# A change to a kernel

A Trainium2 kernel in Tile for eight cores. Each change is traced through the code before it is run; then its result is given, and at the end why.

## The inputs

From the reference program:

~~~python
kernel_name = 'mk_hybrid_d1_jaxref_r8_0824bc'
~~~

The reference program's inputs, by name, type and shape, before any split over the cores:

~~~text
L0_attn_a_x: bfloat16 [1, 1024, 512]
L0_attn_a_wq: bfloat16 [512, 512]
L0_attn_a_wk: bfloat16 [512, 512]
L0_attn_a_wv: bfloat16 [512, 512]
L0_attn_a_wo: bfloat16 [512, 512]
L0_attn_b_Wq: bfloat16 [4096, 512]
L0_attn_b_Wk: bfloat16 [1024, 512]
L0_attn_b_Wv: bfloat16 [1024, 512]
L0_attn_b_Wo: bfloat16 [512, 4096]
L0_attn_b_q_norm_w: bfloat16 [128]
L0_attn_b_k_norm_w: bfloat16 [128]
L0_ffn_W_base: bfloat16 [512, 512]
L0_ffn_b_base: bfloat16 [512]
L0_ffn_W_router: bfloat16 [8, 512]
L0_ffn_lora_A: bfloat16 [8, 16, 512]
L0_ffn_lora_B: bfloat16 [8, 512, 16]
~~~

## The kernel

This version passes the check below.

~~~python
import math
import ml_dtypes
import numpy as np
import concourse.bass as bass
from concourse import mybir
BF = mybir.dt.bfloat16
F32 = mybir.dt.float32
AF = mybir.ActivationFunctionType
AX = mybir.AxisListType
OP = mybir.AluOpType
G8 = [list(range(8))]
ALL = ("core_a", "core_b", "hbm")
NEG = -1e30
def input_shard_spec():
    return {
        "L0_attn_a_wq": (ALL, None),
        "L0_attn_a_wk": (ALL, None),
        "L0_attn_a_wv": (ALL, None),
        "L0_attn_b_Wq": (ALL, None),
        "L0_attn_b_Wk": (ALL, None),
        "L0_attn_b_Wv": (ALL, None),
        "L0_attn_b_Wo": (None, ALL),
    }
def _tables():
    t = np.arange(1024, dtype=np.float64).reshape(8, 128).T
    trig = np.concatenate([np.cos(t), np.sin(t)], axis=1).astype(np.float32)
    u = np.arange(1024)[None, :] - 896 - np.arange(128)[:, None]
    rel = np.where(u <= 0, -u.astype(np.float32), np.float32(-NEG)).astype(np.float32)
    d = np.arange(1024)[None, :] - np.arange(128)[:, None]
    relk = np.where(d >= 0, -d.astype(np.float32), np.float32(NEG)).astype(np.float32)
    start = 2 ** (-(2 ** (-(math.log2(32) - 3))))
    sl = np.array([start * start**i for i in range(32)], dtype=np.float32)
    slopes = np.broadcast_to(sl.reshape(8, 1, 4), (8, 128, 4)).copy()
    i = np.arange(128)
    mask_q = np.where(i[None, :] <= i[:, None], 0.0, NEG).astype(np.float32)
    bsel = np.zeros((128, 240), dtype=np.float32)
    bsel[i, 112 + i % 16] = 1.0
    packed = np.concatenate([np.eye(128, dtype=np.float32), mask_q, mask_q.T, (i[:, None] <= i[None, :]).astype(np.float32), bsel], axis=1).astype(ml_dtypes.bfloat16)
    return trig, rel, relk, slopes, packed
def kernel(tc, ins, outs):
    nc = tc.nc
    out = outs[0]
    trig_np, rel_np, relk_np, slopes_np, packed_np = _tables()
    trig_d = nc.inline_tensor(trig_np, name="trig")
    rel_d = nc.inline_tensor(rel_np, name="rel")
    relk_d = nc.inline_tensor(relk_np, name="relk")
    slopes_d = nc.inline_tensor(slopes_np, name="slopes")
    packed_d = nc.inline_tensor(packed_np, name="packed")
    from contextlib import ExitStack
    with ExitStack() as es:
        es.enter_context(tc.manual_schedule(engines={mybir.EngineType.SP}))
        cst = es.enter_context(tc.sbuf_pool(name="cst", bufs=1))
        wrk = es.enter_context(tc.sbuf_pool(name="wrk", bufs=2))
        phase = {}
        def open_psum(name, nbig, nmid, nmisc):
            if phase:
                phase["es"].close()
            phase["es"] = ExitStack()
            phase["ps"] = phase["es"].enter_context(tc.psum_pool(name=name, bufs=1))
            phase["n"] = (nbig, nmid, nmisc)
            phase["id"] = name
            es.push(lambda *a, e=phase["es"]: e.close() if phase.get("es") is e else None)
        def big():
            return phase["ps"].tile([128, 1024], F32, name="big" + phase["id"], tag="big", bufs=phase["n"][0])
        def mid(shape, dt):
            return phase["ps"].tile(shape, dt, name="mid" + phase["id"], tag="mid", bufs=phase["n"][1])
        def misc(shape, dt):
            return phase["ps"].tile(shape, dt, name="misc" + phase["id"], tag="misc", bufs=phase["n"][2])
        open_psum("pa", 1, 3, 3)
        x_in = ins["L0_attn_a_x"][0]
        xn = cst.tile([128, 8, 512], BF, name="xn")
        packb = cst.tile([128, 752], BF, name="packb")
        wqk = cst.tile([128, 512], BF, name="wqk")
        wv = cst.tile([64, 512], BF, name="wv")
        trig = cst.tile([128, 2, 8], F32, name="trig_s")
        nc.sync.dma_start(out=xn[:, 0, :], in_=x_in[0:128])
        nc.scalar.dma_start(out=packb[:, 0:512], in_=packed_d[:, 0:512])
        nc.sync.dma_start(out=wqk[0:64], in_=ins["L0_attn_a_wq"][:, :])
        nc.scalar.dma_start(out=wqk[64:128], in_=ins["L0_attn_a_wk"][:, :])
        nc.sync.dma_start(out=wv[:], in_=ins["L0_attn_a_wv"][:, :])
        nc.scalar.dma_start(out=trig[:].rearrange("p a b -> p (a b)"), in_=trig_d[:, :])
        nc.sync.dma_start(out=xn[:, 1, :], in_=x_in[128:256])
        nc.sync.dma_start(out=xn[:, 2:4, :], in_=x_in[256:512].rearrange("(j p) c -> p j c", p=128))
        nc.sync.dma_start(out=xn[:, 4:8, :], in_=x_in[512:1024].rearrange("(j p) c -> p j c", p=128))
        xT = cst.tile([128, 4, 1024], BF, name="xT")
        for c in range(4):
            nc.sync.dma_start_transpose(out=xT[:, c, 512:1024], in_=x_in[512:1024, 128 * c:128 * c + 128])
        def weight_T(name, src, rows=512):
            t = cst.tile([128, 4, rows], BF, name=name)
            for c in range(4):
                nc.sync.dma_start_transpose(out=t[:, c, :], in_=src[:, 128 * c:128 * c + 128])
            return t
        relk = cst.tile([128, 1024], F32, name="relk_s")
        nc.sync.dma_start(out=relk[:], in_=relk_d[:, :])
        pid = nc.sync.partition_id()
        slope = cst.tile([128, 4], F32, name="slope")
        nc.sync.dma_start(out=slope[:], in_=slopes_d[bass.ds(pid, 1), :, :].rearrange("o p f -> (o p) f"))
        woT = weight_T("woT", ins["L0_attn_a_wo"])
        wbT = weight_T("wbT", ins["L0_ffn_W_base"])
        wqT = weight_T("wqT", ins["L0_attn_b_Wq"])
        wobT = weight_T("wobT", ins["L0_attn_b_Wo"])
        nc.sync.dma_start(out=packb[:, 512:752], in_=packed_d[:, 512:752])
        la_n = cst.tile([128, 512], BF, name="la_n")
        nc.sync.dma_start(out=la_n[:], in_=ins["L0_ffn_lora_A"][:, :, :].rearrange("e r d -> (e r) d"))
        wr_n = cst.tile([8, 512], BF, name="wr_n")
        nc.sync.dma_start(out=wr_n[:], in_=ins["L0_ffn_W_router"][:, :])
        lb_n = cst.tile([128, 8, 4, 16], BF, name="lb_n")
        nc.sync.dma_start(out=lb_n[:].rearrange("p e a r -> p (e a) r"), in_=ins["L0_ffn_lora_B"][:, :, :].rearrange("e (a p) r -> p (e a) r", p=128))
        wkv_n = cst.tile([128, 2, 512], BF, name="wkv_n")
        nc.sync.dma_start(out=wkv_n[:, 0, :], in_=ins["L0_attn_b_Wk"][:, :])
        nc.sync.dma_start(out=wkv_n[:, 1, :], in_=ins["L0_attn_b_Wv"][:, :])
        bb = cst.tile([1, 512], BF, name="bb")
        nc.sync.dma_start(out=bb[:], in_=ins["L0_ffn_b_base"][:].unsqueeze(0))
        nw = cst.tile([128, 2], BF, name="nw")
        nc.sync.dma_start(out=nw[:, 0:1], in_=ins["L0_attn_b_q_norm_w"][:].unsqueeze(1))
        nc.sync.dma_start(out=nw[:, 1:2], in_=ins["L0_attn_b_k_norm_w"][:].unsqueeze(1))
        rel = cst.tile([128, 1024], F32, name="rel_s")
        nc.sync.dma_start(out=rel[:], in_=rel_d[:, :])
        XR = cst.tile([128, 512], BF, name="XR")
        x_rows = x_in.rearrange("(j r p) f -> r j p f", j=8, r=8)[bass.ds(pid, 1)]
        for j in range(8):
            nc.sync.dma_start(out=XR[16 * j:16 * j + 16], in_=x_rows[0, j])
        ident = packb[:, 0:128]
        mask_q = packb[:, 128:256]
        mask_k = packb[:, 256:384]
        tri = packb[:, 384:512]
        bsel = packb[:, 512:752]
        mhalf = cst.tile([128, 8], F32, name="mhalf")
        nc.vector.memset(mhalf[:], -0.5)
        phalf = cst.tile([128, 4], F32, name="phalf")
        nc.vector.memset(phalf[:], 0.5)
        ones = cst.tile([128, 128], BF, name="ones")
        nc.vector.memset(ones[:], 1.0)
        wsc = cst.tile([128, 1], F32, name="wsc")
        nc.vector.memset(wsc[0:64], 0.25)
        nc.vector.memset(wsc[64:128], 1.0)
        mask_k4 = cst.tile([128, 4, 128], BF, name="mask_k4")
        stage = cst.tile([128, 8, 640], BF, name="stage")
        vaug = cst.tile([128, 8, 4, 17], BF, name="vaug")
        qst = stage[:].rearrange("p j (h x) -> p j h x", x=160)
        kst = stage[:, :, 512:640].rearrange("p j (h x) -> p j h x", x=32)
        nc.vector.memset(stage[:, 0:5, :], 0.0)
        nc.vector.memset(kst[:, 0:5, :, 16], 1.0)
        nc.gpsimd.memset(stage[:, 5:8, :], 0.0)
        nc.gpsimd.memset(kst[:, 5:8, :, 16], 1.0)
        nc.gpsimd.memset(vaug[:], 1.0)
        def evict(dst, src, eng):
            if eng == "a":
                nc.scalar.copy(dst, src)
            else:
                nc.vector.tensor_copy(dst, src)
        def transpose4(dst, src_of, eng, rows=128, n=4):
            pt = misc([128, n, 128], BF)
            for i in range(n):
                nc.tensor.transpose(pt[:, i, 0:rows], src_of(i), ident[0:rows, 0:rows])
            evict(dst, pt[:, :, 0:rows], eng)
        def merge_lists(*lists):
            items = []
            for n, (steps, lo, hi) in enumerate(lists):
                for i, f in enumerate(steps):
                    items.append((lo + (hi - lo) * (i + 0.5) / len(steps), n, i, f))
            items.sort(key=lambda e: e[:3])
            return [e[3] for e in items]
        def run(steps):
            for f in steps:
                f()
        wsum = cst.tile([128, 2], F32, name="wsum")
        wscr = cst.tile([64, 512], BF, name="wscr")
        wng = cst.tile([128, 2], F32, name="wng")
        wqk_c = cst.tile([128, 512], BF, name="wqk_c")
        wv_c = cst.tile([64, 512], BF, name="wv_c")
        wqkvT = cst.tile([128, 4, 192], BF, name="wqkvT")
        FAST = 4
        rst = cst.tile([128, 8], F32, name="rst")
        cs8 = cst.tile([128, 8, 2], F32, name="cs8")
        KT = cst.tile([128, 1024], BF, name="KT")
        Qz = cst.tile([128, 8, 4, 128], BF, name="Qz")
        sums_a = cst.tile([128, 8, 4], F32, name="sums_a")
        Oa = cst.tile([128, 8, 64], BF, name="Oa")
        R1 = cst.tile([128, 8, 64], BF, name="R1")
        ve8 = cst.tile([128, 8], F32, name="ve8")
        def stats(j):
            st = wrk.tile([128, 6], F32, name="bnst", tag="bnst")
            mv = wrk.tile([128, 2], F32, name="bnmv", tag="bnmv")
            nc.vector.bn_stats(st[:], xn[:, j, :])
            nc.vector.bn_aggr(mv[:], st[:])
            nc.vector.tensor_scalar(ve8[:, j:j + 1], mv[:, 1:2], 1e-5, None, OP.add)
        def rstds(j0, j1):
            nc.gpsimd.tensor_tensor(rst[:, j0:j1], ve8[:, j0:j1], mhalf[:, 0:j1 - j0], OP.pow)
            return nc.vector.tensor_mul(cs8[:, j0:j1, :].rearrange("p j i -> p i j"), trig[:, :, j0:j1], rst[:, j0:j1].unsqueeze(1).to_broadcast([128, 2, j1 - j0]))
        def xpose(j, eng):
            transpose4(xT[:, :, 128 * j:128 * j + 128], lambda i: xn[:, j, 128 * i:128 * i + 128], eng)
        proj_act = [None]
        def proj(j):
            pq = misc([128, 192], F32)
            for c in range(4):
                nc.tensor.matmul(pq[:], lhsT=xT[:, c, 128 * j:128 * j + 128], rhs=wqkvT[:, c, :], start=c == 0, stop=c == 3)
            A = wrk.tile([128, 8, 8, 2], F32, name="ropeA", tag="ropeA", bufs=3)
            B = wrk.tile([128, 8, 8, 2], F32, name="ropeB", tag="ropeB", bufs=3)
            nc.scalar.activation(A[:].rearrange("p a b c -> p (a b c)"), pq[:, 0:128], AF.Copy, scale=cs8[:, j, 0:1])
            nc.scalar.activation(B[:].rearrange("p a b c -> p (a b c)"), pq[:, 0:128], AF.Copy, scale=cs8[:, j, 1:2])
            proj_act[0] = nc.scalar.activation(vaug[:, j, :, 0:16], pq[:, 128:192].rearrange("p (h d) -> p h d", h=4), AF.Copy, scale=rst[:, j:j + 1])
            for g, dst in ((4, kst), (0, qst)):
                eng = nc.vector if g and j > 4 else nc.gpsimd
                eng.tensor_tensor(dst[:, j, :, 0:8], A[:, g:g + 4, :, 0], B[:, g:g + 4, :, 1], OP.subtract)
                eng.tensor_tensor(dst[:, j, :, 8:16], A[:, g:g + 4, :, 1], B[:, g:g + 4, :, 0], OP.add)
        def flip_k(j):
            pt = misc([128, 128], BF)
            nc.tensor.transpose(pt[:], stage[:, j, 512:640], ident)
            nc.vector.tensor_copy(KT[:, 128 * j:128 * j + 128], pt[:])
        def flip_q(j):
            pt = misc([128, 4, 128], BF)
            for h in range(4):
                nc.tensor.transpose(pt[:, h, :], stage[:, j, 128 * h:128 * h + 128], ident)
            nc.vector.tensor_copy(Qz[:, j], pt[:])
        n2q = cst.tile([128, 4, 4], F32, name="n2q")
        n2k = cst.tile([128, 8, 4], F32, name="n2k")
        k2 = cst.tile([128, 4], BF, name="k2")
        km = cst.tile([4, 1], F32, name="km")
        dg = cst.tile([4, 4], F32, name="dg")
        onesf = cst.tile([4, 128], F32, name="onesf")
        nc.vector.memset(onesf[:], 1.0)
        c2 = cst.tile([128, 4, 4], F32, name="c2")
        cb = cst.tile([128, 4, 4], F32, name="cb")
        def norms_k(j0, j1):
            n = j1 - j0
            sq = wrk.tile([128, n, 4, 16], BF, name="sqk", tag="sqk")
            nc.vector.tensor_tensor(sq[:], kst[:, j0:j1, :, 0:16], kst[:, j0:j1, :, 0:16], OP.mult)
            nc.vector.reduce_sum(n2k[:, j0:j1, :], sq[:], axis=AX.X)
        def norms_q(j):
            sq = wrk.tile([128, 4, 16], BF, name="sqq", tag="sqq")
            nc.vector.tensor_tensor(sq[:], qst[:, j, :, 0:16], qst[:, j, :, 0:16], OP.mult)
            nc.vector.reduce_sum(n2q[:, j - 4, :], sq[:], axis=AX.X)
            nc.vector.tensor_scalar(n2q[:, j - 4, :], n2q[:, j - 4, :], 1e-12, None, OP.add)
            pool_last[0] = nc.gpsimd.tensor_tensor(c2[:, j - 4, :], n2q[:, j - 4, :], phalf[:], OP.pow)
        def kmax():
            nc.vector.reduce_max(k2[:], n2k[:].rearrange("p j h -> p h j"), axis=AX.X)
            pt = misc([4, 128], BF)
            nc.tensor.transpose(pt[:], k2[:], ident)
            nc.vector.reduce_max(km[:], pt[:], axis=AX.X)
            nc.vector.tensor_scalar(km[:], km[:], 1.0404, 1e-12, OP.mult, OP.add)
            pool_last[0] = nc.gpsimd.tensor_tensor(kmr[:], km[:], phalf[0:4, 0:1], OP.pow)
        sc3 = cst.tile([128, 3, 4, 4], F32, name="sc3")
        smx = cst.tile([128, 4, 4], F32, name="smx")
        def samples_a():
            for n, kk in enumerate((kst[:, 4:8, :, 0:16], kst[:, 0:1, :, 0:16].to_broadcast([128, 4, 4, 16]), kst[:, 1:2, :, 0:16].to_broadcast([128, 4, 4, 16]))):
                sq = wrk.tile([128, 4, 4, 16], BF, name="sqs", tag="sqs", bufs=2)
                nc.vector.tensor_tensor(sq[:], qst[:, 4:8, :, 0:16], kk, OP.mult)
                nc.vector.reduce_sum(sc3[:, n], sq[:], axis=AX.X)
            nc.vector.tensor_tensor(smx[:], sc3[:, 0], sc3[:, 1], OP.max)
            nc.vector.tensor_tensor(smx[:], smx[:], sc3[:, 2], OP.max)
        pool_last = [None]
        kmr = cst.tile([4, 1], F32, name="kmr")
        def bound_a():
            nc.vector.tensor_scalar(dg[:], ident[0:4, 0:4], kmr[:], None, OP.mult)
            kb = misc([128, 4], F32)
            nc.tensor.matmul(kb[:], lhsT=onesf[:], rhs=dg[:], start=True, stop=True)
            nc.vector.tensor_tensor(cb[:], c2[:], kb[:].unsqueeze(1).to_broadcast([128, 4, 4]), OP.mult)
            nc.vector.tensor_scalar(qst[:, 4:8, :, 16], cb[:], -1.0, 74.0, OP.mult, OP.add)
        def max_pass_a(j):
            n = (j + 1) * 128
            steps = []
            def pair(hp):
                S = big()
                for i in range(2):
                    nc.tensor.matmul(S[:, 512 * i:512 * i + n], lhsT=Qz[:, j, hp + i, :], rhs=KT[:, 0:n], start=True, stop=True)
                    nc.tensor.matmul(S[:, 512 * i + n - 128:512 * i + n], lhsT=ident, rhs=mask_q, start=False, stop=True, skip_group_check=True)
                nc.vector.reduce_max(qst[:, j, hp:hp + 2, 16], S[:].rearrange("p (a b) -> p a b", a=2)[:, :, 0:n], axis=AX.X, negate=True)
            def single(h):
                S = big()
                nc.tensor.matmul(S[:, 512:n], lhsT=Qz[:, j, h, :], rhs=KT[:, 512:n], start=True, stop=True)
                nc.tensor.matmul(S[:, n - 128:n], lhsT=ident, rhs=mask_q, start=False, stop=True, skip_group_check=True)
                nc.tensor.matmul(S[:, 0:512], lhsT=Qz[:, j, h, :], rhs=KT[:, 0:512], start=True, stop=True)
                nc.vector.reduce_max(qst[:, j, h, 16:17], S[:, 0:n], axis=AX.X, negate=True)
            if j < 4:
                steps += [lambda: pair(0), lambda: pair(2)]
            else:
                steps += [(lambda h=h: single(h)) for h in range(4)]
            steps.append(lambda: flip_q(j))
            return steps
        last_act = [None]
        last_pe = [None]
        last_dve = [None]
        def exp_pass_a(j, exact):
            box = {}
            def group(kb):
                if "PT" not in box:
                    box["PT"] = wrk.tile([128, 8, 4, 128], BF, name="PTa", tag="PT")
                PT = box["PT"]
                S = mid([128, 4, 128], F32)
                last_pe[0] = nc.tensor.matmul(S[:].rearrange("p a b -> p (a b)"), lhsT=KT[:, 128 * kb:128 * kb + 128], rhs=Qz[:, j].rearrange("p a b -> p (a b)"), start=True, stop=True)
                if kb == j and exact:
                    nc.tensor.matmul(S[:].rearrange("p a b -> p (a b)"), lhsT=ident, rhs=mask_k4[:].rearrange("p a b -> p (a b)"), start=False, stop=True, skip_group_check=True)
                last_act[0] = nc.scalar.activation(PT[:, kb], S[:], AF.Exp)
                if kb == j and not exact:
                    last_dve[0] = nc.vector.scalar_tensor_tensor(PT[:, kb], PT[:, kb], 3e38, tri.unsqueeze(1).to_broadcast([128, 4, 128]), OP.min, OP.mult)
            def pv(hs):
                if hs[0] == 0:
                    box["O"] = misc([128, 4, 17], F32)
                O = box["O"]
                for h in hs:
                    for kb in range(j + 1):
                        nc.tensor.matmul(O[:, h, :], lhsT=box["PT"][:, kb, h, :], rhs=vaug[:, kb, h, :], start=kb == 0, stop=kb == j)
            def norm():
                O = box["O"]
                nc.vector.tensor_scalar(sums_a[:, j, :], O[:, :, 16], 1e-37, None, OP.max)
                rec = wrk.tile([128, 4], F32, name="reca", tag="reca")
                nc.vector.reciprocal(rec[:], sums_a[:, j, :])
                nc.vector.tensor_mul(Oa[:, j, :].rearrange("p (h d) -> p h d", h=4), O[:, :, 0:16], rec[:].unsqueeze(2).to_broadcast([128, 4, 16]))
            order = [j] + list(range(j))
            return [(lambda kb=kb: group(kb)) for kb in order], [lambda: pv([0, 1]), lambda: pv([2, 3]), norm]
        stats(0)
        c0 = rstds(0, 1)
        xpose(0, "a")
        nc.vector.reduce_sum(wsum[:, 0:1], wqk[:], axis=AX.X)
        nc.scalar.activation(wscr[:], wv[:], AF.Copy, accum_out=wsum[0:64, 1:2])
        nc.vector.tensor_scalar(wng[:, 0:1], wsum[:, 0:1], -1.0 / 512, None, OP.mult)
        wc = nc.vector.tensor_scalar(wqk_c[:], wqk[:], wng[:, 0:1], wsc[:], OP.add, OP.mult)
        transpose4(wqkvT[:, :, 0:128], lambda i: wqk_c[:, 128 * i:128 * i + 128], "v")
        nc.vector.tensor_scalar(wng[0:64, 1:2], wsum[0:64, 1:2], -1.0 / 512, None, OP.mult)
        wvc = nc.vector.tensor_scalar(wv_c[:], wv[:], wng[0:64, 1:2], None, OP.add)
        transpose4(wqkvT[:, :, 128:192], lambda i: wv_c[:, 128 * i:128 * i + 128], "v", rows=64)
        with tc.issue_after(wvc.ins):
            stats(1)
            stats(2)
        nc.gpsimd.tensor_copy(mask_k4[:], mask_k.unsqueeze(1).to_broadcast([128, 4, 128]))
        c1 = rstds(1, 3)
        xpose(1, "a")
        proj(0)
        xpose(2, "a")
        proj(1)
        with tc.issue_after(c1.ins):
            stats(3)
            stats(4)
        c2_ = rstds(3, 5)
        with tc.issue_after(c1.ins):
            xpose(3, "v")
        flip_k(0)
        flip_q(0)
        proj(2)
        with tc.issue_after(c2_.ins):
            stats(5)
            stats(6)
            stats(7)
        rstds(5, 8)
        xs = {}
        tl = {}
        for j in range(8):
            xs[j], tl[j] = exp_pass_a(j, j < FAST)
        m = [max_pass_a(j) for j in range(4)]
        proj(3)
        flip_k(1)
        proj(4)
        m[0][0]()
        m[0][1]()
        flip_k(2)
        proj(5)
        flip_q(0)
        flip_q(1)
        proj(6)
        flip_k(3)
        norms_k(0, 4)
        xs[0][0]()
        norms_q(4)
        proj(7)
        flip_k(4)
        flip_k(5)
        norms_q(5)
        flip_k(6)
        flip_k(7)
        norms_k(4, 8)
        kmax()
        with tc.issue_after(pool_last[0].ins):
            norms_q(6)
            norms_q(7)
        decay = cst.tile([128, 8, 4, 128], BF, name="decay")
        def make_decay(h):
            nc.scalar.activation(decay[:, :, h, :], relk[:].rearrange("p (a b) -> p a b", a=8), AF.Exp, scale=slope[:, h:h + 1])
        with tc.issue_after(proj_act[0].ins):
            for h in range(4):
                make_decay(h)
        m[1][0]()
        m[1][1]()
        flip_q(2)
        bound_a()
        samples_a()
        flip_q(1)
        nc.vector.tensor_tensor(smx[:], smx[:], cb[:], OP.subtract)
        smin = cst.tile([128, 1], F32, name="smin")
        nc.vector.tensor_reduce(smin[:], smx[:].rearrange("p a b -> p (a b)"), axis=AX.X, op=OP.min)
        sbad = cst.tile([128, 1], BF, name="sbad")
        nc.vector.tensor_scalar(sbad[:], smin[:], -144.0, None, OP.is_lt)
        bad_ps = misc([1, 1], F32)
        nc.tensor.matmul(bad_ps[:], lhsT=sbad[:], rhs=ones[:, 0:1], start=True, stop=True)
        flag_a = cst.tile([1, 1], mybir.dt.int32, name="flag_a")
        nc.vector.tensor_scalar(flag_a[:], bad_ps[:], 0.5, None, OP.is_gt)
        run(xs[1])
        run(tl[0])
        bad_a = nc.values_load(flag_a[0:1, 0:1], min_val=0, max_val=1)
        with tc.If(bad_a > 0):
            for j in range(FAST, 8):
                nc.vector.memset(qst[:, j, :, 16:17], 0.0)
                flip_q(j)
                run(max_pass_a(j)[:-1])
        flip_q(4)
        flip_q(5)
        run(merge_lists((xs[4], 0.0, 1.0), (tl[1] + [m[2][0], m[2][1]], 0.0, 0.8)))
        flip_q(2)
        flip_q(3)
        run(merge_lists((xs[5], 0.0, 1.0), (tl[4] + [m[3][0], lambda: flip_q(6), m[3][1]], 0.1, 1.0)))
        run(merge_lists((xs[2], 0.0, 1.0), (tl[5], 0.0, 1.0)))
        flip_q(3)
        run(merge_lists((xs[3], 0.0, 1.0), (tl[2] + [lambda: flip_q(7)], 0.1, 0.9)))
        run(merge_lists((xs[6], 0.0, 1.0), (tl[3], 0.1, 0.9)))
        fx = [last_pe[0].ins, last_dve[0].ins]
        arT = cst.tile([128, 4, 136], BF, name="arT")
        lbc = cst.tile([128, 4, 8, 16], BF, name="lbc")
        lbT = cst.tile([128, 512], BF, name="lbT")
        wkvT = cst.tile([128, 4, 256], BF, name="wkvT")
        bbc = cst.tile([128, 512], F32, name="bbc")
        wqk_s = cst.tile([128, 1], F32, name="wqk_s")
        def prep_bbc():
            bbp = misc([128, 512], F32)
            nc.tensor.matmul(bbp[:], lhsT=ones[0:1, :], rhs=bb[:], start=True, stop=True)
            nc.vector.tensor_copy(bbc[:], bbp[:])
        def prep_w():
            nc.vector.tensor_mul(wqk_s[:], nw[:, 0:1], nw[:, 1:2])
            nc.vector.tensor_scalar(wqk_s[:], wqk_s[:], 1.0 / math.sqrt(128.0), None, OP.mult)
        prep = [
            lambda: transpose4(arT[:, :, 0:128], lambda i: la_n[:, 128 * i:128 * i + 128], "v"),
            lambda: transpose4(arT[:, :, 128:136], lambda i: wr_n[:, 128 * i:128 * i + 128], "v", rows=8),
            lambda: nc.vector.tensor_copy(lbc[:], lb_n[:].rearrange("p e a r -> p a e r")),
            lambda: transpose4(lbT[:].rearrange("p (a b) -> p a b", a=4), lambda i: lbc[:, i].rearrange("p e r -> p (e r)"), "v"),
            lambda: transpose4(wkvT[:, :, 0:128], lambda c: wkv_n[:, 0, 128 * c:128 * c + 128], "v"),
            lambda: transpose4(wkvT[:, :, 128:256], lambda c: wkv_n[:, 1, 128 * c:128 * c + 128], "v"),
            prep_bbc,
            prep_w,
        ]
        guard = [woT, wbT, wqT, wobT]
        gscr = cst.tile([128, 4], BF, name="gscr")
        with tc.issue_after(nc.gpsimd.tensor_copy(gscr[:], Oa[:, 4, 0:4]).ins):
            for i, t in enumerate(guard):
                guard_last = nc.gpsimd.tensor_copy(R1[:, 0, 4 * i:4 * i + 4], t[:, :, 0])
        with tc.collective(replica_groups=G8, shared_outs=[R1[:]], sems=1) as cc:
            tot = 0
            def send(j):
                return cc.remote_dma_broadcast_einops(R1[16 * j:16 * j + 16], Oa[:, j, :], remote_sem=cc.sems[0], rearrange="R (S p) f -> S p R f")
            for j in range(6):
                tot += send(j)
            with tc.issue_after(fx[0]), tc.issue_after(fx[1]):
                run(merge_lists((xs[7], 0.0, 1.0), (tl[6], 0.1, 0.7), (prep, 0.3, 0.95)))
            tot += send(6)
            run(tl[7])
            last_act_fence = last_act[0].ins
            tot += send(7)
            cc.wait_inc(cc.sems[0], tot, acquire=[R1[:]])
        open_psum("pb", 0, 5, 3)
        def centre(x, sm, out):
            mn = wrk.tile([128, 1], F32, name="mn", tag="mn")
            nc.vector.tensor_scalar(mn[:], sm[:], -1.0 / 512, None, OP.mult)
            scr = wrk.tile([128, 512], BF, name="scr", tag="scr")
            vs = wrk.tile([128, 1], F32, name="vs", tag="vs")
            nc.scalar.activation(scr[:], x[:], AF.Square, bias=mn[:], accum_out=vs[:])
            if out is not None:
                nc.vector.tensor_scalar(out[:], x[:], mn[:], None, OP.add)
            ve = wrk.tile([128, 1], F32, name="ve", tag="ve")
            nc.vector.tensor_scalar(ve[:], vs[:], 1.0 / 512, 1e-5, OP.mult, OP.add)
            rs = wrk.tile([128, 1], F32, name="rs", tag="rs")
            nc.gpsimd.tensor_tensor(rs[:], ve[:], mhalf[:, 0:1], OP.pow)
            return mn, rs
        def flip4(dst, src):
            for i, eng in ((0, "v"), (2, "a")):
                pt = misc([128, 2, 128], BF)
                for k in range(2):
                    nc.tensor.transpose(pt[:, k, :], src[:, 128 * (i + k):128 * (i + k) + 128], ident)
                evict(dst[:, i:i + 2, :], pt[:], eng)
        def ffn(x, sm, dst, dsum):
            xc = wrk.tile([128, 512], BF, name="xc", tag="xh")
            mn = wrk.tile([128, 1], F32, name="mn", tag="mn")
            nc.vector.tensor_scalar(mn[:], sm[:], -1.0 / 512, None, OP.mult)
            nc.vector.tensor_scalar(xc[:], x[:], mn[:], None, OP.add)
            scr = wrk.tile([128, 512], BF, name="scr", tag="scr")
            vs = wrk.tile([128, 1], F32, name="vs", tag="vs")
            nc.scalar.activation(scr[:], x[:], AF.Square, bias=mn[:], accum_out=vs[:])
            xcT = wrk.tile([128, 4, 128], BF, name="xcT", tag="xcT")
            flip4(xcT[:], xc)
            ve = wrk.tile([128, 1], F32, name="ve", tag="ve")
            nc.vector.tensor_scalar(ve[:], vs[:], 1.0 / 512, 1e-5, OP.mult, OP.add)
            rs = wrk.tile([128, 1], F32, name="rs", tag="rs")
            nc.gpsimd.tensor_tensor(rs[:], ve[:], mhalf[:, 0:1], OP.pow)
            xb = wrk.tile([128, 512], F32, name="xb", tag="xb")
            nc.gpsimd.tensor_tensor(xb[:], x[:], bbc[:], OP.add)
            hr = mid([128, 136], F32)
            for c in range(4):
                nc.tensor.matmul(hr[:], lhsT=xcT[:, c, :], rhs=arT[:, c, :], start=c == 0, stop=c == 3)
            y = mid([128, 512], F32)
            for c in range(4):
                nc.tensor.matmul(y[:], lhsT=xcT[:, c, :], rhs=wbT[:, c, :], start=c == 0, stop=False)
            mx = wrk.tile([128, 8], F32, name="mx", tag="mx")
            nc.vector.max(mx[:], hr[:, 128:136])
            ts = wrk.tile([128, 1], F32, name="ts", tag="ts")
            nc.vector.scalar_tensor_tensor(ts[:], mx[:, 0:1], mx[:, 1:2], rs[:], OP.add, OP.mult)
            nb = wrk.tile([128, 1], F32, name="nb", tag="nb")
            nc.vector.tensor_scalar(nb[:], ts[:], -0.5, None, OP.mult)
            th = wrk.tile([128, 8], F32, name="th", tag="th")
            nc.scalar.activation(th[:], hr[:, 128:136], AF.Tanh, scale=rs[:], bias=nb[:])
            sel = wrk.tile([128, 8], F32, name="sel", tag="sel")
            nc.vector.tensor_scalar(sel[:], hr[:, 128:136], mx[:, 1:2], None, OP.is_ge)
            gate = wrk.tile([128, 8], F32, name="gate", tag="gate")
            nc.vector.scalar_tensor_tensor(gate[:], th[:], 1.0, sel[:], OP.add, OP.mult)
            hg = wrk.tile([128, 8, 16], BF, name="hg", tag="hg")
            nc.vector.tensor_mul(hg[:], hr[:, 0:128].rearrange("p (e r) -> p e r", e=8), gate[:].unsqueeze(2).to_broadcast([128, 8, 16]))
            hT = wrk.tile([128, 1, 128], BF, name="hT", tag="hT")
            transpose4(hT[:], lambda i: hg[:].rearrange("p e r -> p (e r)"), "v", n=1)
            nc.tensor.matmul(y[:], lhsT=hT[:, 0, :], rhs=lbT[:], start=False, stop=True)
            if dsum is None:
                nc.vector.scalar_tensor_tensor(dst, y[:], rs[:], xb[:], OP.mult, OP.add)
            else:
                nc.vector.scalar_tensor_tensor(dst, y[:], rs[:], xb[:], OP.mult, OP.add, accum_out=dsum)
        aT = cst.tile([128, 4, 128], BF, name="aT")
        R1f = R1[:].rearrange("p a b -> p (a b)")
        flip4(aT[:], R1f)
        y = mid([128, 512], F32)
        for c in range(4):
            nc.tensor.matmul(y[:], lhsT=aT[:, c, :], rhs=woT[:, c, :], start=c == 0, stop=c == 3)
        x1 = cst.tile([128, 512], F32, name="x1")
        sm1 = cst.tile([128, 1], F32, name="sm1")
        nc.vector.scalar_tensor_tensor(x1[:], y[:], 1.0, XR[:], OP.mult, OP.add, accum_out=sm1[:])
        x2 = cst.tile([128, 512], F32, name="x2")
        sm2 = cst.tile([128, 1], F32, name="sm2")
        ffn(x1, sm1, x2[:], sm2[:])
        pay2 = cst.tile([128, 4, 128], BF, name="pay2")
        mn, rs = centre(x2, sm2, None)
        xh = wrk.tile([128, 512], BF, name="xh", tag="xh")
        nc.vector.tensor_scalar(xh[:], x2[:], mn[:], rs[:], OP.add, OP.mult)
        flip4(pay2[:], xh)
        XT = cst.tile([128, 8, 512], BF, name="XT")
        with tc.collective(replica_groups=G8, shared_outs=[XT[:]], sems=1) as cc:
            n = cc.remote_dma_broadcast_einops(XT[:], pay2[:].rearrange("p a b -> p (a b)"), remote_sem=cc.sems[0], repeat="R p f -> S p R f")
            cc.wait_inc(cc.sems[0], n, acquire=[XT[:]])
        XTv = XT[:].rearrange("c r (k j p) -> c k j r p", k=4, j=8)
        QB = cst.tile([128, 8, 4, 128], BF, name="QB")
        KB = cst.tile([128, 1024], BF, name="KB")
        VB = cst.tile([128, 8, 129], BF, name="VB")
        Ob = cst.tile([128, 8, 512], BF, name="Ob")
        R3 = cst.tile([128, 8, 512], BF, name="R3")
        km2 = cst.tile([128, 8], F32, name="km2")
        kbd = cst.tile([128, 8], F32, name="kbd")
        shift = cst.tile([128, 8], F32, name="shift")
        gate_b = cst.tile([128, 1], F32, name="gate_b")
        flag = cst.tile([1, 1], mybir.dt.int32, name="flag")
        nc.gpsimd.memset(VB[:, :, 128:129], 1.0)
        with tc.issue_after(guard_last.ins):
            nc.gpsimd.memset(Ob[:], 0.0)
        def project_b(j):
            box = {}
            def mm():
                xj = wrk.tile([128, 4, 128], BF, name="xj", tag="xj", bufs=3)
                nc.vector.tensor_copy(xj[:].rearrange("c k (r p) -> c k r p", r=8), XTv[:, :, j])
                kv = mid([128, 256], F32)
                for c in range(4):
                    nc.tensor.matmul(kv[:], lhsT=xj[:, c, :], rhs=wkvT[:, c, :], start=c == 0, stop=c == 3)
                q = mid([128, 512], F32)
                for c in range(4):
                    nc.tensor.matmul(q[:], lhsT=xj[:, c, :], rhs=wqT[:, c, :], start=c == 0, stop=c == 3)
                box["q"], box["kv"] = q, kv
            def stats():
                q, kv = box["q"], box["kv"]
                ss = wrk.tile([128, 5], F32, name="ss", tag="ss")
                sk1 = wrk.tile([128, 128], BF, name="sk1", tag="sk1")
                nc.scalar.activation(sk1[:], kv[:, 0:128], AF.Square, accum_out=ss[:, 4:5])
                nc.scalar.copy(VB[:, j, 0:128], kv[:, 128:256])
                sq = wrk.tile([128, 4, 128], F32, name="sq", tag="sq")
                box["fa"] = nc.scalar.activation(sq[:].rearrange("p a b -> p (a b)"), q[:], AF.Square).ins
                box["fd"] = nc.vector.reduce_sum(ss[:, 0:4], sq[:], axis=AX.X).ins
                nc.vector.tensor_scalar(ss[:], ss[:], 1.0 / 128.0, 1e-6, OP.mult, OP.add)
                ri = wrk.tile([128, 5], F32, name="ri", tag="ri")
                nc.gpsimd.tensor_tensor(ri[:], ss[:], mhalf[:, 0:5], OP.pow)
                box["ri"] = ri
            def scale():
                qk = wrk.tile([128, 5, 128], BF, name="qkn", tag="qkn")
                nc.scalar.activation(qk[:, 4, :], box["kv"][:, 0:128], AF.Copy, scale=box["ri"][:, 4:5])
                nc.vector.tensor_mul(qk[:, 0:4, :], box["q"][:].rearrange("p (a b) -> p a b", a=4), box["ri"][:, 0:4].unsqueeze(2).to_broadcast([128, 4, 128]))
                box["qk"] = qk
            def flip():
                qk = box["qk"]
                pt = misc([128, 5, 128], BF)
                for i in (4, 0, 1, 2, 3):
                    nc.tensor.transpose(pt[:, i, :], qk[:, i, :], ident)
                nc.vector.tensor_scalar(KB[:, 128 * j:128 * j + 128], pt[:, 4, :], wqk_s[:], None, OP.mult)
                nc.scalar.copy(QB[:, j], pt[:, 0:4, :])
                sk = wrk.tile([128, 128], BF, name="sk", tag="sk")
                nc.gpsimd.tensor_tensor(sk[:], KB[:, 128 * j:128 * j + 128], KB[:, 128 * j:128 * j + 128], OP.mult)
                box["sk"] = sk
            def bound():
                kn = misc([128, 128], F32)
                nc.tensor.matmul(kn[:], lhsT=ones[:], rhs=box["sk"][:], start=True, stop=True)
                nc.vector.reduce_max(km2[:, j:j + 1], kn[:], axis=AX.X)
                if j:
                    nc.vector.tensor_tensor(km2[:, j:j + 1], km2[:, j:j + 1], km2[:, j - 1:j], OP.max)
            return [mm, stats, scale, flip, bound, box]
        def shifts_b(j0, j1):
            cm = wrk.tile([128, j1 - j0], F32, name="cm", tag="cm")
            nc.vector.tensor_scalar(cm[:], km2[:, j0:j1], 1.0201 * 128.0, 1e-12, OP.mult, OP.max)
            nc.gpsimd.tensor_tensor(kbd[:, j0:j1], cm[:], phalf[:, 0:j1 - j0], OP.pow)
            nc.vector.tensor_scalar(shift[:, j0:j1], kbd[:, j0:j1], -1.0, 76.0, OP.mult, OP.add)
        def attend_b(j):
            box = {}
            def group(kb):
                if "PT" not in box:
                    box["PT"] = wrk.tile([128, 8, 4, 128], BF, name="PTb", tag="PT")
                PT = box["PT"]
                S = mid([128, 512], F32)
                nc.tensor.matmul(S[:], lhsT=KB[:, 128 * kb:128 * kb + 128], rhs=QB[:, j].rearrange("p h q -> p (h q)"), start=True, stop=True)
                E = wrk.tile([128, 512], BF, name="Eb", tag="Eb", bufs=4)
                nc.scalar.activation(E[:], S[:], AF.Exp, bias=shift[:, j:j + 1])
                nc.vector.tensor_tensor(PT[:, kb].rearrange("p h q -> p (h q)"), E[:], decay[:, j - kb].rearrange("p h q -> p (h q)"), OP.mult)
            def pv(hs):
                O = mid([128, 2, 129], F32)
                box[hs[0]] = O
                for h in hs:
                    for kb in range(j + 1):
                        nc.tensor.matmul(O[:, h % 2, :], lhsT=box["PT"][:, kb, h, :], rhs=VB[:, kb, :], start=kb == 0, stop=kb == j)
            def norm(hs):
                if hs[0] == 0:
                    box["on"] = wrk.tile([128, 4, 128], BF, name="on", tag="on")
                O = box[hs[0]]
                sm = wrk.tile([128, 2], F32, name="smb", tag="smb")
                nc.vector.tensor_scalar(sm[:], O[:, :, 128], 1e-37, None, OP.max)
                rec = wrk.tile([128, 2], F32, name="recb", tag="recb")
                nc.vector.reciprocal(rec[:], sm[:])
                nc.vector.tensor_mul(box["on"][:, hs[0]:hs[0] + 2, :], O[:, :, 0:128], rec[:].unsqueeze(2).to_broadcast([128, 2, 128]))
            def flip():
                oT = wrk.tile([128, 4, 128], BF, name="oT", tag="oT")
                on = box["on"]
                transpose4(oT[:], lambda i: on[:, i, :], "a")
                box["oT"] = oT
            def outp():
                yb = misc([128, 512], F32)
                for h in range(4):
                    nc.tensor.matmul(yb[:], lhsT=box["oT"][:, h, :], rhs=wobT[:, h, :], start=h == 0, stop=h == 3)
                nc.vector.scalar_tensor_tensor(Ob[:, j, :], yb[:], gate_b[:], Ob[:, j, :], OP.mult, OP.add)
            return [(lambda kb=kb: group(kb)) for kb in range(j + 1)], [lambda: pv([0, 1]), lambda: norm([0, 1]), lambda: pv([2, 3]), lambda: norm([2, 3]), flip, outp]
        def attend_b_exact():
            onx = wrk.tile([128, 8, 4, 128], BF, name="onx", tag="PT")
            with tc.For_i(0, 4, 1) as h:
                for j in range(8):
                    n = (j + 1) * 128
                    tabs = wrk.tile([128, 1024], F32, name="tabx", tag="tabx", bufs=1)
                    nc.vector.tensor_scalar(tabs[:, 0:n], rel[:, 1024 - n:1024], slope[:, bass.ds(h, 1)], -1.0, OP.mult, OP.mult)
                    qx = wrk.tile([128, 128], BF, name="qx", tag="qx")
                    nc.vector.tensor_copy(qx[:], QB[:, j, bass.ds(h, 1), :].rearrange("p o q -> p (o q)"))
                    sb = wrk.tile([128, 1024], F32, name="sbx", tag="sbx", bufs=1)
                    nm = wrk.tile([128, 2], F32, name="nmx", tag="nmx")
                    nc.vector.memset(nm[:], -3e38)
                    for k0 in range(0, n, 512):
                        k1 = min(k0 + 512, n)
                        S = mid([128, 512], F32)
                        nc.tensor.matmul(S[:, 0:k1 - k0], lhsT=qx[:], rhs=KB[:, k0:k1], start=True, stop=True)
                        nc.vector.tensor_tensor_reduce(sb[:, k0:k1], S[:, 0:k1 - k0], tabs[:, k0:k1], 1.0, -3e38, OP.add, OP.max, accum_out=nm[:, k0 // 512:k0 // 512 + 1])
                    mx = wrk.tile([128, 1], F32, name="mxx", tag="mxx")
                    nc.vector.reduce_max(mx[:], nm[:], axis=AX.X)
                    nc.vector.tensor_scalar(mx[:], mx[:], -1.0, None, OP.mult)
                    P = wrk.tile([128, 1024], BF, name="Px", tag="Px", bufs=1)
                    sums = wrk.tile([128, 1], F32, name="sums", tag="sums")
                    nc.scalar.activation(P[:, 0:n], sb[:, 0:n], AF.Exp, bias=mx[:], accum_out=sums[:])
                    pt = misc([128, 8, 128], BF)
                    for kb in range(j + 1):
                        nc.tensor.transpose(pt[:, kb, :], P[:, 128 * kb:128 * kb + 128], ident)
                    PT = wrk.tile([128, 8, 128], BF, name="PTx", tag="PTx", bufs=1)
                    nc.scalar.copy(PT[:, 0:j + 1, :], pt[:, 0:j + 1, :])
                    O = mid([128, 128], F32)
                    for kb in range(j + 1):
                        nc.tensor.matmul(O[:], lhsT=PT[:, kb, :], rhs=VB[:, kb, 0:128], start=kb == 0, stop=kb == j)
                    rec = wrk.tile([128, 1], F32, name="recx", tag="recx")
                    nc.vector.reciprocal(rec[:], sums[:])
                    nc.vector.tensor_scalar(onx[:, j, bass.ds(h, 1), :].rearrange("p o q -> p (o q)"), O[:], rec[:], None, OP.mult)
            with tc.For_i(0, 8, 1) as jj:
                ox = wrk.tile([128, 4, 128], BF, name="ox", tag="on")
                nc.vector.tensor_copy(ox[:], onx[:, bass.ds(jj, 1), :, :].rearrange("p o a b -> p (o a) b"))
                oT = wrk.tile([128, 4, 128], BF, name="oTx", tag="oT")
                transpose4(oT[:], lambda i: ox[:, i, :], "v")
                yb = misc([128, 512], F32)
                for h in range(4):
                    nc.tensor.matmul(yb[:], lhsT=oT[:, h, :], rhs=wobT[:, h, :], start=h == 0, stop=h == 3)
                nc.scalar.copy(Ob[:, bass.ds(jj, 1), :].rearrange("p o c -> p (o c)"), yb[:])
        pb = [project_b(j) for j in range(8)]
        ab = [attend_b(j) for j in range(8)]
        def fenced(f, i):
            if i < 8:
                with tc.issue_after(pb[i][5]["fa"]), tc.issue_after(pb[i][5]["fd"]):
                    f()
            else:
                f()
        for i in range(12):
            steps = []
            for d, k in ((0, (0, 1)), (1, (2,)), (2, (3,)), (3, (4,))):
                if 0 <= i - d < 8:
                    steps += [(lambda f=pb[i - d][n]: fenced(f, i)) if n == 2 else pb[i - d][n] for n in k]
            if i == 7:
                steps.append(lambda: shifts_b(0, 4))
            if i == 10:
                steps.append(lambda: shifts_b(4, 8))
            fill = []
            if i == 8:
                fill = ab[1][0]
            elif i == 9:
                fill = ab[2][0]
            elif i == 10:
                fill = ab[1][1][0:4]
            run(merge_lists((steps, 0.0, 1.0), (fill, 0.1, 1.1)))
        nc.vector.tensor_scalar(gate_b[:], kbd[:, 7:8], 74.0, None, OP.is_le)
        nc.vector.tensor_scalar(flag[:], kbd[0:1, 7:8], 74.0, None, OP.is_gt)
        bad = nc.values_load(flag[0:1, 0:1], min_val=0, max_val=1)
        with tc.If(bad > 0):
            attend_b_exact()
        order = [1, 2, 3, 7, 6, 5, 4, 0]
        y = None
        with tc.collective(replica_groups=G8, shared_outs=[R3[:]], sems=2) as cc:
            def send3(j, k):
                return cc.remote_dma_broadcast_einops(R3[:, j, :], Ob[:, j, :], remote_sem=cc.sems[k], rearrange="R (S p) f -> S (R p) f")
            tot = 0
            prev = ab[1][1][4:]
            pj = 1
            for j in order[1:]:
                cur = ab[j][0] if j != 2 else []
                tails = ab[2][1] if j == 2 else []
                if j == 2:
                    run(prev)
                    tot += send3(1, 0)
                    prev, pj = ab[2][1], 2
                    continue
                run(merge_lists((cur, 0.0, 1.0), (prev, 0.1, 0.9)))
                tot += send3(pj, 0)
                prev, pj = ab[j][1], j
            run(prev)
            n2 = send3(pj, 1)
            cc.wait_inc(cc.sems[0], tot, acquire=[R3[:, 1:8, :]])
            y = mid([128, 512], F32)
            for j in range(1, 8):
                nc.tensor.matmul(y[:], lhsT=bsel[:, 112 - 16 * j:240 - 16 * j], rhs=R3[:, j, :], start=j == 1, stop=False)
            cc.wait_inc(cc.sems[1], n2, acquire=[R3[:, 0, :]])
        nc.tensor.matmul(y[:], lhsT=bsel[:, 112:240], rhs=R3[:, 0, :], start=False, stop=True)
        x3 = cst.tile([128, 512], F32, name="x3")
        sm3 = cst.tile([128, 1], F32, name="sm3")
        nc.vector.scalar_tensor_tensor(x3[:], y[:], 1.0, x2[:], OP.mult, OP.add, accum_out=sm3[:])
        x4 = cst.tile([128, 512], BF, name="x4")
        ffn(x3, sm3, x4[:], None)
        RF = XT
        with tc.collective(replica_groups=G8, shared_outs=[RF[:]], sems=1) as cc:
            n = cc.remote_dma_broadcast_einops(RF[:], x4[:], remote_sem=cc.sems[0], repeat="R p f -> S p R f")
            cc.wait_inc(cc.sems[0], n, acquire=[RF[:]])
        ov = out[0].rearrange("(j r p) f -> j p r f", j=8, r=8)
        for j in range(8):
            nc.sync.dma_start(out=ov[j], in_=RF[16 * j:16 * j + 16])
~~~

## The check

Each version is built for the chip and then run in the instruction-level simulator with its race detector on. The run must end, and the outputs must be finite and agree with the reference within bounds. A version can fail by a data race, a semaphore race, a deadlock, NaN or inf, wrong values, a read of memory that it has not written, or a refusal by the build. The simulator fills memory that was never written with NaN and refuses most reads of bytes that still belong to an earlier tile. Tile gives a tile its slot at its first write; tiles of one tag take their slots in the order in which the code first writes them, while other ready work may be reordered; a deadlock over slots is found when the kernel is built.

## Change 1, to the kernel above

~~~diff
--- before.py
+++ after.py
@@ -285,7 +285,7 @@
             box = {}
             def group(kb):
                 if "PT" not in box:
-                    box["PT"] = wrk.tile([128, 8, 4, 128], BF, name="PTa", tag="PT")
+                    box["PT"] = wrk.tile([128, 8, 4, 128], BF, name="PTa", tag="PT", bufs=3)
                 PT = box["PT"]
                 S = mid([128, 4, 128], F32)
                 last_pe[0] = nc.tensor.matmul(S[:].rearrange("p a b -> p (a b)"), lhsT=KT[:, 128 * kb:128 * kb + 128], rhs=Qz[:, j].rearrange("p a b -> p (a b)"), start=True, stop=True)
@@ -405,13 +405,9 @@
         flip_q(4)
         flip_q(5)
         run(merge_lists((xs[4], 0.0, 1.0), (tl[1] + [m[2][0], m[2][1]], 0.0, 0.8)))
-        flip_q(2)
-        flip_q(3)
-        run(merge_lists((xs[5], 0.0, 1.0), (tl[4] + [m[3][0], lambda: flip_q(6), m[3][1]], 0.1, 1.0)))
-        run(merge_lists((xs[2], 0.0, 1.0), (tl[5], 0.0, 1.0)))
-        flip_q(3)
-        run(merge_lists((xs[3], 0.0, 1.0), (tl[2] + [lambda: flip_q(7)], 0.1, 0.9)))
-        run(merge_lists((xs[6], 0.0, 1.0), (tl[3], 0.1, 0.9)))
+        run(merge_lists((xs[5], 0.0, 1.0), (tl[4] + [lambda: flip_q(2), m[3][0], lambda: flip_q(3), lambda: flip_q(6)], 0.1, 1.0)))
+        run(merge_lists((xs[2], 0.0, 1.0), (tl[5] + [m[3][1]], 0.0, 1.0)))
+        run(merge_lists((xs[6], 0.0, 1.0), (tl[2] + [lambda: flip_q(3), lambda: flip_q(7)], 0.1, 0.9)))
         fx = [last_pe[0].ins, last_dve[0].ins]
         arT = cst.tile([128, 4, 136], BF, name="arT")
         lbc = cst.tile([128, 4, 8, 16], BF, name="lbc")
@@ -445,10 +441,12 @@
             tot = 0
             def send(j):
                 return cc.remote_dma_broadcast_einops(R1[16 * j:16 * j + 16], Oa[:, j, :], remote_sem=cc.sems[0], rearrange="R (S p) f -> S p R f")
-            for j in range(6):
+            for j in (0, 1, 2, 4, 5):
                 tot += send(j)
             with tc.issue_after(fx[0]), tc.issue_after(fx[1]):
-                run(merge_lists((xs[7], 0.0, 1.0), (tl[6], 0.1, 0.7), (prep, 0.3, 0.95)))
+                run(merge_lists((xs[3], 0.0, 1.0), (tl[6], 0.1, 0.7)))
+                run(merge_lists((xs[7], 0.0, 1.0), (tl[3], 0.1, 0.4), (prep, 0.3, 0.95)))
+            tot += send(3)
             tot += send(6)
             run(tl[7])
             last_act_fence = last_act[0].ins
@@ -539,11 +537,11 @@
             n = cc.remote_dma_broadcast_einops(XT[:], pay2[:].rearrange("p a b -> p (a b)"), remote_sem=cc.sems[0], repeat="R p f -> S p R f")
             cc.wait_inc(cc.sems[0], n, acquire=[XT[:]])
         XTv = XT[:].rearrange("c r (k j p) -> c k j r p", k=4, j=8)
-        QB = cst.tile([128, 8, 4, 128], BF, name="QB")
-        KB = cst.tile([128, 1024], BF, name="KB")
+        QB = Qz
+        KB = KT
         VB = cst.tile([128, 8, 129], BF, name="VB")
-        Ob = cst.tile([128, 8, 512], BF, name="Ob")
-        R3 = cst.tile([128, 8, 512], BF, name="R3")
+        Ob = xT[:].rearrange("p c t -> p (c t)").rearrange("p (j f) -> p j f", j=8)
+        R3 = xn
         km2 = cst.tile([128, 8], F32, name="km2")
         kbd = cst.tile([128, 8], F32, name="kbd")
         shift = cst.tile([128, 8], F32, name="shift")
@@ -551,7 +549,7 @@
         flag = cst.tile([1, 1], mybir.dt.int32, name="flag")
         nc.gpsimd.memset(VB[:, :, 128:129], 1.0)
         with tc.issue_after(guard_last.ins):
-            nc.gpsimd.memset(Ob[:], 0.0)
+            nc.gpsimd.memset(Ob, 0.0)
         def project_b(j):
             box = {}
             def mm():
@@ -608,7 +606,7 @@
             box = {}
             def group(kb):
                 if "PT" not in box:
-                    box["PT"] = wrk.tile([128, 8, 4, 128], BF, name="PTb", tag="PT")
+                    box["PT"] = wrk.tile([128, 8, 4, 128], BF, name="PTb", tag="PT", bufs=3)
                 PT = box["PT"]
                 S = mid([128, 512], F32)
                 nc.tensor.matmul(S[:], lhsT=KB[:, 128 * kb:128 * kb + 128], rhs=QB[:, j].rearrange("p h q -> p (h q)"), start=True, stop=True)
@@ -642,7 +640,7 @@
                 nc.vector.scalar_tensor_tensor(Ob[:, j, :], yb[:], gate_b[:], Ob[:, j, :], OP.mult, OP.add)
             return [(lambda kb=kb: group(kb)) for kb in range(j + 1)], [lambda: pv([0, 1]), lambda: norm([0, 1]), lambda: pv([2, 3]), lambda: norm([2, 3]), flip, outp]
         def attend_b_exact():
-            onx = wrk.tile([128, 8, 4, 128], BF, name="onx", tag="PT")
+            onx = wrk.tile([128, 8, 4, 128], BF, name="onx", tag="PT", bufs=3)
             with tc.For_i(0, 4, 1) as h:
                 for j in range(8):
                     n = (j + 1) * 128
@@ -699,38 +697,34 @@
                     steps += [(lambda f=pb[i - d][n]: fenced(f, i)) if n == 2 else pb[i - d][n] for n in k]
             if i == 7:
                 steps.append(lambda: shifts_b(0, 4))
-            if i == 10:
-                steps.append(lambda: shifts_b(4, 8))
             fill = []
             if i == 8:
-                fill = ab[1][0]
+                fill = ab[2][0]
             elif i == 9:
-                fill = ab[2][0]
+                fill = ab[3][0]
             elif i == 10:
-                fill = ab[1][1][0:4]
+                fill = ab[2][1][0:4]
             run(merge_lists((steps, 0.0, 1.0), (fill, 0.1, 1.1)))
-        nc.vector.tensor_scalar(gate_b[:], kbd[:, 7:8], 74.0, None, OP.is_le)
-        nc.vector.tensor_scalar(flag[:], kbd[0:1, 7:8], 74.0, None, OP.is_gt)
+        nc.vector.tensor_scalar(flag[:], km2[0:1, 7:8], 74.0 * 74.0 / (1.0201 * 128.0), None, OP.is_gt)
+        nc.vector.tensor_scalar(gate_b[:], km2[:, 7:8], 74.0 * 74.0 / (1.0201 * 128.0), None, OP.is_le)
+        shifts_b(4, 8)
         bad = nc.values_load(flag[0:1, 0:1], min_val=0, max_val=1)
         with tc.If(bad > 0):
             attend_b_exact()
-        order = [1, 2, 3, 7, 6, 5, 4, 0]
+        order = [2, 3, 7, 6, 5, 4, 1, 0]
         y = None
         with tc.collective(replica_groups=G8, shared_outs=[R3[:]], sems=2) as cc:
             def send3(j, k):
                 return cc.remote_dma_broadcast_einops(R3[:, j, :], Ob[:, j, :], remote_sem=cc.sems[k], rearrange="R (S p) f -> S (R p) f")
             tot = 0
-            prev = ab[1][1][4:]
-            pj = 1
-            for j in order[1:]:
-                cur = ab[j][0] if j != 2 else []
-                tails = ab[2][1] if j == 2 else []
-                if j == 2:
-                    run(prev)
-                    tot += send3(1, 0)
-                    prev, pj = ab[2][1], 2
-                    continue
-                run(merge_lists((cur, 0.0, 1.0), (prev, 0.1, 0.9)))
+            prev = ab[2][1][4:]
+            pj = 2
+            run(merge_lists((ab[7][0], 0.0, 1.0), (prev + ab[3][1], 0.0, 0.9)))
+            tot += send3(2, 0)
+            tot += send3(3, 0)
+            prev, pj = ab[7][1], 7
+            for j in order[3:]:
+                run(merge_lists((ab[j][0], 0.0, 1.0), (prev, 0.1, 0.9)))
                 tot += send3(pj, 0)
                 prev, pj = ab[j][1], j
             run(prev)
~~~

### Trace

1. The hunks in order.
 - `PTa` gains `bufs=3` on tag `PT` in `wrk` (8 x 4 x 128 x 2 = 8192 bytes a slot).
 - The phase-a order changes: `flip_q(2)`, `flip_q(3)`, `m[3][0]`, `m[3][1]`, `xs[3]` and `tl[3]` move. This touches `Qz`, `qst` column 16, and tags `big`, `mid`, `misc`.
 - The first collective sends 0, 1, 2, 4, 5 early and 3 later. `xs[3]` and `tl[3]` now run inside it.
 - `QB`, `KB`, `Ob`, `R3` become `Qz`, `KT`, a view of `xT`, and `xn`. The memset of `Ob` takes the view itself.
 - `PTb` and `onx` gain `bufs=3`.
 - Fills at i = 8, 9, 10 become `ab[2]`, `ab[3]`, and the first four tails of 2. `flag` and `gate_b` read `km2`, and `shifts_b(4, 8)` moves behind them.
 - The last attention order becomes 2, 3, 7, 6, 5, 4, 1, 0.

2. Slots of `PT` in phase a. First writes come in the order 0, 1, 4, 5, 2, 6, 3, 7.
 - Block 5 is the fourth and takes block 0's slot. `run(tl[0])` precedes it.
 - Block 2 takes block 1's slot, whose readers `tl[1]` run beside `xs[4]`.
 - Block 6 takes block 4's (`tl[4]` beside `xs[5]`), block 3 takes block 5's (`tl[5]` beside `xs[2]`), and block 7 takes block 2's (`tl[2]` beside `xs[6]`).
 Every release is traced before the reuse, so no slot cycle forms. One extra slot is 8 KiB, while the four aliases remove 8 + 2 + 8 + 8 = 26 KiB. Space falls.

3. Who writes `Qz[:, j]` before each reader? The only writer in phase a is `flip_q(j)`, by `nc.vector.tensor_copy(Qz[:, j], pt[:])`. `Qz` has no memset; the zeros go into `stage`. The calls traced before the changed block are:
 - `flip_q(0)` after `flip_k(0)`;
 - `flip_q(0)` and `flip_q(1)` after `proj(5)`;
 - `flip_q(2)` after `m[1]`;
 - `flip_q(1)` after `samples_a()`;
 - in the `If`, `flip_q(j)` for `range(FAST, 8)`, which is 4 to 7;
 - `flip_q(4)` and `flip_q(5)`.
 No call with 3 occurs among them. In the old text the first was the bare `flip_q(3)` just before `run(merge_lists((xs[5], ...` and the diff removes that line.

4. Now the new `xs[5]` line: `tl[4] + [lambda: flip_q(2), m[3][0], lambda: flip_q(3), lambda: flip_q(6)], 0.1, 1.0`. `tl[4]` has three entries, so the list has seven. Position i is 0.1 + 0.9 (i + 0.5) / 7.
 - `flip_q(2)` is i = 3, at 0.55.
 - `m[3][0]` is i = 4, at 0.679.
 - `flip_q(3)` is i = 5, at 0.807.
 - `flip_q(6)` is i = 6, at 0.936.
 `merge_lists` sorts by position, so `m[3][0]` is traced before `flip_q(3)`.

5. What does `m[3][0]` read? With j = 3 it is `pair(0)`, n = 512. For i = 0 and 1 it issues `nc.tensor.matmul(S[:, 512 * i:512 * i + n], lhsT=Qz[:, j, hp + i, :], rhs=KT[:, 0:n], ...)`, so the stationary operands are `Qz[:, 3, 0, :]` and `Qz[:, 3, 1, :]`.

 Could these hold something valid anyway? `Qz` is one `cst` tile with its own name and tag, first written at `flip_q(0)`. That write covers index 0 of dimension 1 only. `Qz[:, 3]` covers bytes 3072 to 4095 of each partition's row, which no write has reached on this core. Could Tile move the later `flip_q(3)` ahead of the matmul? It is a write after that read in trace order, so the tracked dependency holds it behind. Moreover, `flip_q(3)` transposes `stage[:, 3, 0:512]`, whose column 16 for heads 0 and 1 is written by the `reduce_max` of this very `pair(0)`. The read therefore precedes any write on every schedule.

6. Consequence past the read: the simulator holds NaN there, so `S` is NaN. `reduce_max` carries that into `qst[:, 3, 0:2, 16]`, then `flip_q(3)` into `Qz[:, 3, 0:2]`, then `xs[3]`. The first event is the read itself.

7. The rest of phase a. `m[3][1]`, now beside `xs[2]`, reads `Qz[:, 3, 2:4]`, written by then with column 16 zero for those heads. The last `flip_q(3)` sits beside `xs[6]`, before `xs[3]`. `flip_q(2)` precedes `xs[2]`, `flip_q(6)` precedes `xs[6]`, and `flip_q(7)` precedes `xs[7]`. Only `pair(0)` of block 3 lost its input.

8. Collective 1. `fx` takes `last_pe` and `last_dve` from `xs[6]`; block 6 is not exact, so `last_dve` is set. `tl[3]` writes `Oa[:, 3, :]` before `tot += send(3)`. Eight sends remain in `tot`.

9. Aliases. `xT` flattens to 4096 columns and splits as 8 x 512, the shape of the old `Ob`. `xn` is [128, 8, 512] BF like `R3`. `Qz` and `KT` match `QB` and `KB` in shape and dtype. The old readers (`proj`, `stats`, `xpose`, `max_pass_a`, `exp_pass_a`) are traced earlier on the same tiles, so Tile orders the new local writes behind them. For remote writes into `xn`, peers send only after the `XT` collective, to which this core contributes after its attention a. `xn` was last read by `stats` and `xpose`. The collective's ready handshake is not printed, but the data chain already supports that order.

10. Phase b. At i = 7 `shifts_b(0, 4)` reads `km2[:, 0:4]`, and `bound(3)` ran at i = 6. `ab[2]` at i = 8 needs `KB` blocks 0 to 2 and `shift[:, 2]`; `ab[3]` at i = 9 needs blocks 0 to 3. Both exist. `bound(7)` runs at i = 10, so `km2[:, 7]` is ready for `flag`. The threshold 74² / (1.0201 x 128) is the old test on `kbd` squared, and the 1e-12 floor does not affect it. With blocks 2 and 3 in `PT`, `onx` has the third slot.

11. Last sends: 2, 3, then the loop over `order[3:]` = 6, 5, 4, 1, 0 sends 7, 6, 5, 4, 1. That is seven on `sems[0]`; block 0 goes on `sems[1]`. The waits agree.

12. Weighing. The slots, aliases, sends and thresholds hold. `m[3][0]` reads `Qz[:, 3, 0:2, :]` before its only writer in phase a, on every schedule and outside any `If`. The forecast is a read of never-written memory at that matmul. If the simulator reports only the NaN fill, it would show as NaN instead, the second possibility.

Verdict before the run: it reads memory that it has not written, or goes out of bounds (chance of passing: 3 in 100).

### Result

The version read memory that it had not written, or went out of bounds.

~~~text
concourse.bass_interp.WorkerFailure: Worker process crashed during simulation: 1 (exit code 1), 2 (exit code 1), 3 (exit code 1), 4 (exit code 1), 5 (exit code 1), 6 (exit code 1), 7 (exit code 1), 8 (exit code 1)
Worker 1 raised RuntimeError: Attempt to read data for sbuf tensor Qz_202 (id: 42) accessed memory that's uninitialized
(The other workers' errors are in this exception's `raised`, and on stderr.)
~~~

## Trying a fix

Steps 3 to 5 found it: worker 1's uninitialized `Qz_202` (id 42) is `Qz`, read by `m[3][0]` ahead of `flip_q(3)`; the crash line lists all eight workers. A repair must trace `flip_q(3)` first; swapping the two entries keeps the rest of the merged order.

~~~diff
--- before.py
+++ after.py
@@ -406,5 +406,5 @@
         flip_q(5)
         run(merge_lists((xs[4], 0.0, 1.0), (tl[1] + [m[2][0], m[2][1]], 0.0, 0.8)))
-        run(merge_lists((xs[5], 0.0, 1.0), (tl[4] + [lambda: flip_q(2), m[3][0], lambda: flip_q(3), lambda: flip_q(6)], 0.1, 1.0)))
+        run(merge_lists((xs[5], 0.0, 1.0), (tl[4] + [lambda: flip_q(2), lambda: flip_q(3), m[3][0], lambda: flip_q(6)], 0.1, 1.0)))
         run(merge_lists((xs[2], 0.0, 1.0), (tl[5] + [m[3][1]], 0.0, 1.0)))
         run(merge_lists((xs[6], 0.0, 1.0), (tl[2] + [lambda: flip_q(3), lambda: flip_q(7)], 0.1, 0.9)))
~~~

`flip_q(3)` now fills all four heads of `Qz[:, 3]`, with column 16 still zero, before `m[3][0]` and `m[3][1]` read them. The later `flip_q(3)` beside `xs[6]` still carries both maxima to `xs[3]`. The list keeps seven entries and needs no new tile. What the first fault may have hidden is the later part: remote writes into `xn`, the view of `xT` as `Ob`, and three `PT` slots. Those were traced as sound, so a pass is likelier. Chance of passing: 85 in 100.

The patched version passed the check.

The pass confirms that tracing `flip_q(3)` before `m[3][0]` cures the fault, and shows no second fault behind it; the patched version was not run on a chip. In the merged order the exchange swaps these two steps and leaves every other step in its place. It adds no wait that the data does not need, and gives up no part of the change. The aliases, the third `PT` slot, the moved sends and the `km2` threshold passed together, so none is proven alone. The code shows no other place to mend.

## Why change 1 failed

The deciding rule, that a range is written before it is read, comes from the check and the code. Before the change a bare `flip_q(3)` ahead of the `xs[5]` line protected these lines.

On a chip the result could be wrong too: leftover SBUF bytes would set the shift of heads 0 and 1 in `qst[:, 3, 0:2, 16]`, which feeds the exponent. How wrong the output gets depends on those bytes (not run).

The trace in hindsight. Steps 3 to 5 decided it and hold: no earlier `flip_q(3)`, the merge positions, then the operand of `pair(0)`. The recount gives the same figures for the positions and for the bytes of `Qz[:, 3]`.

Step 12 left open whether the NaN fill would be reported instead; the message settles that the read is refused, so step 6's spread of NaN was not run. Step 9 noted that the ready handshake is not printed and rested on the data chain instead.

The patched version keeps the aliases, the third `PT` slot, the moved sends and the `km2` threshold, and the simulator found no fault in them together.

To carry over. When a separate call that fills part of a buffer is folded into a merged step list, compute the merge positions and confirm that the first write of each index, here `flip_q(3)`, is traced before the first step that reads it.
